# A change to a kernel

A Trainium2 kernel in Tile for eight cores. Each change is traced through the code before it is run; then its result is given, and at the end why.

## The inputs

From the reference program:

~~~python
kernel_name = 'mk_flamingo_gated_d1_seqx_r4_1268f4'
~~~

The reference program's inputs, by name, type and shape, before any split over the cores:

~~~text
x: bfloat16 [32, 112, 256]
ctx_1024: bfloat16 [32, 375, 256]
g_xattn: bfloat16 [1]
g_ffn: bfloat16 [1]
L0_xattn_ln_m_g: bfloat16 [256]
L0_xattn_ln_m_b: bfloat16 [256]
L0_xattn_ln_l_g: bfloat16 [256]
L0_xattn_ln_l_b: bfloat16 [256]
L0_xattn_Wq: bfloat16 [256, 1024]
L0_xattn_Wkv: bfloat16 [256, 2048]
L0_xattn_Wout: bfloat16 [1024, 256]
L0_ffn_gate_w: bfloat16 [256, 8]
L0_ffn_w1: bfloat16 [8, 256, 1024]
L0_ffn_b1: bfloat16 [8, 1024]
L0_ffn_w2: bfloat16 [8, 1024, 256]
L0_ffn_b2: bfloat16 [8, 256]
~~~

## The kernel

This version passes the check below.

~~~python
from contextlib import ExitStack
import concourse.bass as bass
import concourse.tile as tile
from concourse import mybir
F32 = mybir.dt.float32
BF = mybir.dt.bfloat16
U32 = mybir.dt.uint32
ALU = mybir.AluOpType
ACT = mybir.ActivationFunctionType
AX = mybir.AxisListType
PSUM = bass.MemoryType.PSUM
NB, LQ, LC, D = 4, 112, 375, 256
H, DH, INNER = 16, 64, 1024
E, F = 8, 1024
EPS = 1e-5
CORES = ("core_a", "core_b", "hbm")
def input_shard_spec():
    return {"x": (CORES, None, None), "ctx_1024": (CORES, None, None)}
def kernel(tc, ins, outs):
    nc = tc.nc
    x, ctx = ins["x"], ins["ctx_1024"]
    wq, wkv, wout = ins["L0_xattn_Wq"], ins["L0_xattn_Wkv"], ins["L0_xattn_Wout"]
    gate_w, w1, b1, w2, b2 = (ins["L0_ffn_" + k] for k in ("gate_w", "w1", "b1", "w2", "b2"))
    out = outs[0]
    with tc.sbuf_pool(name="const", bufs=1) as cp, ExitStack() as stack, \
            tc.tile_pool(name="psum", bufs=2, space=PSUM) as pp:
        wp = stack.enter_context(tc.sbuf_pool(name="work", bufs=2))
        ctx_sb = [cp.tile([125, 3, D], BF, name=f"ctx{b}") for b in range(NB)]
        x_sb = cp.tile([LQ, NB, D], BF, name="x_sb")
        wkv_sb = cp.tile([128, 2, 2 * INNER], BF, name="wkv_sb")
        wq_sb = cp.tile([128, 2, INNER], BF, name="wq_sb")
        wout_sb = cp.tile([128, 8, D], BF, name="wout_sb")
        lnv = cp.tile([8, 128], BF, name="lnv")
        gg = cp.tile([128, 2], BF, name="gg")
        w1_sb = [cp.tile([128, 2, F], BF, name=f"w1_{e}") for e in range(E)]
        w2_sb = [cp.tile([128, 8, D], BF, name=f"w2_{e}") for e in range(E)]
        gate_sb = cp.tile([128, 2, E], BF, name="gate_sb")
        b1r = cp.tile([64, 128], BF, name="b1r")
        b2_sb = cp.tile([E, D], BF, name="b2_sb")
        wkv_v = wkv[:, :].rearrange("(k p) n -> p k n", p=128)
        nc.sync.dma_start(out=ctx_sb[0][:], in_=ctx[0].rearrange("(c p) d -> p c d", p=125))
        nc.scalar.dma_start(out=x_sb[:], in_=x[:, :, :].rearrange("b p d -> p b d"))
        for i, n in enumerate(("ln_m_g", "ln_m_b", "ln_l_g", "ln_l_b")):
            nc.gpsimd.dma_start(out=lnv[2 * i:2 * i + 2, :],
                                in_=ins["L0_xattn_" + n][:].rearrange("(k p) -> k p", p=128))
        nc.sync.dma_start(out=wkv_sb[:, :, 0:INNER], in_=wkv_v[:, :, 0:INNER])
        nc.scalar.dma_start(out=wq_sb[:], in_=wq[:, :].rearrange("(k p) n -> p k n", p=128))
        nc.sync.dma_start(out=wkv_sb[:, :, INNER:], in_=wkv_v[:, :, INNER:])
        for b in range(1, NB):
            nc.sync.dma_start(out=ctx_sb[b][:], in_=ctx[b].rearrange("(c p) d -> p c d", p=125))
        nc.gpsimd.dma_start(out=gg[:, 0:1], in_=ins["g_xattn"][:].partition_broadcast(128))
        nc.gpsimd.dma_start(out=gg[:, 1:2], in_=ins["g_ffn"][:].partition_broadcast(128))
        nc.sync.dma_start(out=wout_sb[:], in_=wout[:, :].rearrange("(k p) n -> p k n", p=128))
        nc.gpsimd.dma_start(out=gate_sb[:], in_=gate_w[:, :].rearrange("(k p) e -> p k e", p=128))
        nc.gpsimd.dma_start(out=b1r[:], in_=b1[:, :].rearrange("e (f p) -> (e f) p", p=128))
        nc.gpsimd.dma_start(out=b2_sb[:], in_=b2[:, :])
        for e in range(E):
            nc.sync.dma_start(out=w1_sb[e][:], in_=w1[e].rearrange("(k p) n -> p k n", p=128))
            nc.sync.dma_start(out=w2_sb[e][:], in_=w2[e].rearrange("(k p) n -> p k n", p=128))
        ident = cp.tile([128, 128], BF, name="ident")
        nc.gpsimd.memset(ident[:], 1.0)
        nc.gpsimd.affine_select(out=ident[:], in_=ident[:], compare_op=ALU.is_equal, fill=0.0,
                                base=0, pattern=[[-1, 128]], channel_multiplier=1)
        mhalf = cp.tile([128, 4], F32, name="mhalf")
        nc.gpsimd.memset(mhalf[:], -0.5)
        mone = cp.tile([128, 1], F32, name="mone")
        nc.gpsimd.memset(mone[:], -1.0)
        iota8 = cp.tile([128, E], F32, name="iota8")
        nc.gpsimd.iota(iota8[:], pattern=[[1, E]], base=0, channel_multiplier=0,
                       allow_small_or_imprecise_dtypes=True)
        tg = cp.tile([128, 2], F32, name="tg")
        nc.scalar.activation(out=tg[:], in_=gg[:], func=ACT.Tanh)
        lng = cp.tile([128, 8], F32, name="lng")
        ps = pp.tile([128, 8], BF, name="mm", bufs=3)
        nc.tensor.transpose(ps[:], lnv[:], ident[0:8, 0:8])
        nc.vector.tensor_copy(out=lng[:], in_=ps[:])
        b1T = cp.tile([128, 64], F32, name="b1T")
        xT = cp.tile([128, 2, NB * LQ + 16], BF, name="xT")
        nc.gpsimd.memset(xT[:, :, NB * LQ:], 0.0)
        x1 = cp.tile([LQ, NB, D], F32, name="x1")
        wts = cp.tile([LQ, NB, E], F32, name="wts")
        wT = cp.tile([E, NB, LQ], BF, name="wT")
        rec = cp.tile([128, NB * H], F32, name="rec")
        KTa = wp.tile([128, NB, 8, 504], BF, name="KTa", bufs=1)
        QTa = wp.tile([128, NB, 8, LQ], BF, name="QTa", bufs=1)
        Va = wp.tile([125, NB, 4, H, DH + 1], BF, name="Va", bufs=1)
        KT, QT, V = ([t[:, b] for b in range(NB)] for t in (KTa, QTa, Va))
        nc.gpsimd.memset(KTa[:, :, :, 487:504], 0.0)
        nc.gpsimd.memset(Va[:, :, :, :, DH:DH + 1], 1.0)
        KS = [(0, 125), (125, 125), (250, 125), (375, 112)]
        def layer_stats(mv, src, j):
            st = wp.tile([128, 6], F32, name="bnst", bufs=4)
            p = src.shape[0]
            nc.vector.bn_stats(out=st[0:p, :], in_=src)
            nc.vector.bn_aggr(out=mv[0:p, j, :], in_=st[0:p, :])
        xnTs = {}
        def norm(b):
            mv = wp.tile([128, 4, 2], F32, name="mv")
            for c in range(3):
                layer_stats(mv, ctx_sb[b][:, c, :], c)
                yield
            layer_stats(mv, x_sb[:, b, :], 3)
            rs = wp.tile([128, 4], F32, name="rs")
            nc.gpsimd.tensor_scalar(out=rs[0:125, 0:3], in0=mv[0:125, 0:3, 1], scalar1=1.0, scalar2=EPS,
                                    op0=ALU.mult, op1=ALU.add)
            nc.gpsimd.tensor_scalar(out=rs[0:LQ, 3:4], in0=mv[0:LQ, 3:4, 1], scalar1=1.0 + EPS,
                                    scalar2=EPS * EPS, op0=ALU.mult, op1=ALU.add)
            nc.gpsimd.tensor_tensor(out=rs[0:125, 0:3], in0=rs[0:125, 0:3], in1=mhalf[0:125, 0:3], op=ALU.pow)
            nc.gpsimd.tensor_tensor(out=rs[0:LQ, 3:4], in0=rs[0:LQ, 3:4], in1=mhalf[0:LQ, 3:4], op=ALU.pow)
            yield
            xn = wp.tile([125, 4, D], BF, name="xn")
            for c in range(4):
                p = KS[c][1]
                src = ctx_sb[b][:, c, :] if c < 3 else x_sb[:, b, :]
                eng = nc.vector if b == 0 else nc.gpsimd
                eng.tensor_scalar(out=xn[0:p, c, :], in0=src, scalar1=mv[0:p, c, 0:1],
                                  scalar2=rs[0:p, c:c + 1], op0=ALU.subtract, op1=ALU.mult)
            yield
            yield
            pt = pp.tile([128, 2, 4, 128], BF, name="mm", bufs=3)
            for c in range(4):
                p = KS[c][1]
                for k in range(2):
                    nc.tensor.transpose(pt[:, k, c, 0:p], xn[0:p, c, k * 128:(k + 1) * 128], ident[0:p, 0:p])
            xnT = xnTs[b] = wp.tile([128, 2, 487], BF, name="xnT")
            for k in range(2):
                nc.scalar.activation(out=xnT[:, k, 0:LC].rearrange("p (c n) -> p c n", c=3), in_=pt[:, k, 0:3, 0:125],
                                     func=ACT.Identity, scale=lng[:, k:k + 1], bias=lng[:, 2 + k:3 + k])
                nc.vector.tensor_scalar(out=xnT[:, k, LC:487], in0=pt[:, k, 3, 0:LQ], scalar1=lng[:, 4 + k:5 + k],
                                        scalar2=lng[:, 6 + k:7 + k], op0=ALU.mult, op1=ALU.add)
            yield
        def proj_q(b, g):
            pq = pp.tile([128, 4, LQ], F32, name="mm", bufs=3)
            for j in range(4):
                i = 4 * g + j
                for k in range(2):
                    nc.tensor.matmul(pq[:, j, :], lhsT=wq_sb[:, k, i * 128:(i + 1) * 128], rhs=xnTs[b][:, k, LC:487],
                                     start=k == 0, stop=k == 1)
            nc.vector.tensor_copy(out=QT[b][:, 4 * g:4 * g + 4, :], in_=pq[:])
        def proj_k(b, i):
            pk = pp.tile([128, 512], F32, name="mm", bufs=3)
            for k in range(2):
                nc.tensor.matmul(pk[:, 0:487], lhsT=wkv_sb[:, k, i * 128:(i + 1) * 128], rhs=xnTs[b][:, k, :],
                                 start=k == 0, stop=k == 1)
            nc.vector.tensor_copy(out=KT[b][:, i, 0:487], in_=pk[:, 0:487])
        def proj_v(b, u):
            c, n = u // 2, u % 2
            s, p = KS[c]
            pv = pp.tile([128, 512], F32, name="mm", bufs=3)
            for k in range(2):
                nc.tensor.matmul(pv[0:p, :], lhsT=xnTs[b][:, k, s:s + p],
                                 rhs=wkv_sb[:, k, INNER + n * 512:INNER + (n + 1) * 512],
                                 start=k == 0, stop=k == 1)
            nc.scalar.copy(out=V[b][0:p, c, n * 8:(n + 1) * 8, 0:DH],
                           in_=pv[0:p, :].rearrange("p (h d) -> p h d", d=DH))
        def project(b):
            for i in range(8):
                if i % 4 == 0:
                    proj_q(b, i // 4)
                proj_k(b, i)
                proj_v(b, i)
                yield
        PT = [wp.tile([128, 2 * 448 + 16], BF, name=f"PT{i}", bufs=1) for i in range(3)]
        for t in PT:
            nc.gpsimd.memset(t[:, 896:], 0.0)
        osbs, pos = {}, {}
        def scores(b, i):
            psc = pp.tile([128, 2, 512], F32, name="s")
            for c in range(4):
                s, p = KS[c]
                for hh in range(2):
                    r = slice(hh * 64, hh * 64 + 64)
                    nc.tensor.matmul(psc[:, hh, c * LQ:(c + 1) * LQ], lhsT=KT[b][r, i, s:s + 128],
                                     rhs=QT[b][r, i, :], start=True, stop=True)
            nc.scalar.activation(out=PT[i % 3][:, 0:896].rearrange("p (h n) -> p h n", h=2), in_=psc[:, :, 0:448],
                                 func=ACT.Exp, scale=DH ** -0.5)
        def values(b, i):
            if i == 0:
                osbs[b] = wp.tile([LQ, H, DH], BF, name="osb")
            if i % 2 == 0:
                pos[b] = pp.tile([128, 4, DH + 1], F32, name="o", bufs=1)
            po, g = pos[b], i // 2
            for hh in range(2):
                h = 2 * i + hh
                for c in range(4):
                    p = KS[c][1]
                    o = hh * 448 + c * LQ
                    nc.tensor.matmul(po[:, h % 4, :], lhsT=PT[i % 3][0:p, o:o + 128], rhs=V[b][0:p, c, h, :],
                                     start=c == 0, stop=c == 3)
            if i % 2 == 1:
                rc = rec[0:LQ, b * H + 4 * g:b * H + 4 * g + 4]
                nc.vector.reciprocal(out=rc, in_=po[0:LQ, :, DH])
                nc.vector.tensor_tensor(out=osbs[b][:, 4 * g:4 * g + 4, :], in0=po[0:LQ, :, 0:DH],
                                        in1=rc.unsqueeze(2).to_broadcast([LQ, 4, DH]), op=ALU.mult)
        def after(b):
            pt = pp.tile([128, 8, LQ], BF, name="mm", bufs=3)
            of = osbs[b][:].rearrange("p h d -> p (h d)")
            for i in range(8):
                nc.tensor.transpose(pt[:, i, :], of[:, i * 128:(i + 1) * 128], ident[0:LQ, 0:LQ])
            oT = wp.tile([128, 8, LQ], BF, name="oT")
            nc.vector.tensor_copy(out=oT[:], in_=pt[:])
            yield
            pa = pp.tile([128, D], F32, name="mm", bufs=3)
            for i in range(8):
                nc.tensor.matmul(pa[0:LQ, :], lhsT=oT[:, i, :], rhs=wout_sb[:, i, :], start=i == 0, stop=i == 7)
            nc.vector.scalar_tensor_tensor(out=x1[:, b, :], in0=pa[0:LQ, :], scalar=tg[0:LQ, 0:1], in1=x_sb[:, b, :],
                                           op0=ALU.mult, op1=ALU.add)
            mv = wp.tile([128, 1, 2], F32, name="mv2")
            layer_stats(mv, x1[:, b, :], 0)
            rs = wp.tile([128, 1], F32, name="rs2")
            nc.gpsimd.tensor_scalar(out=rs[0:LQ, :], in0=mv[0:LQ, :, 1], scalar1=1.0, scalar2=EPS,
                                    op0=ALU.mult, op1=ALU.add)
            nc.gpsimd.tensor_tensor(out=rs[0:LQ, :], in0=rs[0:LQ, :], in1=mhalf[0:LQ, 0:1], op=ALU.pow)
            yield
            xf = wp.tile([LQ, D], F32, name="xf")
            nc.vector.tensor_scalar(out=xf[:], in0=x1[:, b, :], scalar1=mv[0:LQ, 0, 0:1], scalar2=rs[0:LQ, :],
                                    op0=ALU.subtract, op1=ALU.mult)
            hl = wp.tile([LQ, 2, D], BF, name="hl")
            nc.vector.tensor_copy(out=hl[:, 0, :], in_=xf[:])
            nc.vector.tensor_tensor(out=hl[:, 1, :], in0=xf[:], in1=hl[:, 0, :], op=ALU.subtract)
            yield
            pt = pp.tile([128, 2, 2, LQ], BF, name="mm", bufs=3)
            for j in range(2):
                for k in range(2):
                    nc.tensor.transpose(pt[:, j, k, :], hl[:, j, k * 128:(k + 1) * 128], ident[0:LQ, 0:LQ])
            lo = wp.tile([128, 2, LQ], BF, name="lo")
            nc.vector.tensor_copy(out=xT[:, :, b * LQ:(b + 1) * LQ], in_=pt[:, 0, :, :])
            nc.vector.tensor_copy(out=lo[:], in_=pt[:, 1, :, :])
            yield
            pl = pp.tile([128, E], F32, name="mm", bufs=3)
            n = 0
            for src in (xT[:, :, b * LQ:(b + 1) * LQ], lo[:]):
                for k in range(2):
                    nc.tensor.matmul(pl[0:LQ, :], lhsT=src[:, k, :], rhs=gate_sb[:, k, :], start=n == 0, stop=n == 3)
                    n += 1
            lg = wp.tile([LQ, E], F32, name="lg")
            nc.vector.tensor_copy(out=lg[:], in_=pl[0:LQ, :])
            mx = wp.tile([LQ, 8], F32, name="mx")
            ix = wp.tile([LQ, 8], U32, name="ix")
            ixf = wp.tile([LQ, 2], F32, name="ixf")
            nc.vector.max(out=mx[:], in_=lg[:])
            nc.vector.max_index(out=ix[:], in_max=mx[:], in_values=lg[:])
            nc.vector.tensor_copy(out=ixf[:], in_=ix[:, 0:2])
            wv = wp.tile([LQ, 2], F32, name="wv")
            nc.gpsimd.tensor_tensor(out=wv[:, 1:2], in0=mx[:, 1:2], in1=mx[:, 0:1], op=ALU.subtract)
            yield
            nc.scalar.activation(out=wv[:, 1:2], in_=wv[:, 1:2], func=ACT.Exp)
            nc.gpsimd.tensor_scalar(out=wv[:, 0:1], in0=wv[:, 1:2], scalar1=1.0, scalar2=None, op0=ALU.add)
            nc.gpsimd.tensor_tensor(out=wv[:, 0:1], in0=wv[:, 0:1], in1=mone[0:LQ, :], op=ALU.pow)
            nc.gpsimd.tensor_tensor(out=wv[:, 1:2], in0=wv[:, 1:2], in1=wv[:, 0:1], op=ALU.mult)
            t = wp.tile([LQ, E], F32, name="t8")
            nc.gpsimd.tensor_scalar(out=t[:], in0=iota8[0:LQ, :], scalar1=ixf[:, 0:1], scalar2=wv[:, 0:1],
                                    op0=ALU.is_equal, op1=ALU.mult)
            nc.gpsimd.tensor_scalar(out=wts[:, b, :], in0=iota8[0:LQ, :], scalar1=ixf[:, 1:2], scalar2=wv[:, 1:2],
                                    op0=ALU.is_equal, op1=ALU.mult)
            nc.gpsimd.tensor_tensor(out=wts[:, b, :], in0=wts[:, b, :], in1=t[:], op=ALU.add)
            wb = wp.tile([LQ, E], BF, name="wb")
            nc.gpsimd.tensor_copy(out=wb[:], in_=wts[:, b, :])
            yield
            pw = pp.tile([128, LQ], BF, name="mm", bufs=3)
            nc.tensor.transpose(pw[0:E, :], wb[:], ident[0:LQ, 0:LQ])
            nc.vector.tensor_copy(out=wT[:, b, :], in_=pw[0:E, :])
            yield
        def step(g):
            if g is not None:
                next(g, None)
        def drain(g):
            if g is not None:
                for _ in g:
                    pass
        if True:
            drain(norm(0))
            for i in range(8):
                if i % 4 == 0:
                    proj_q(0, i // 4)
                proj_v(0, i)
                if i == 7:
                    proj_k(0, 0)
            drain(norm(1))
            aft = None
            for b in range(NB):
                prj = project(b + 1) if b + 1 < NB else None
                nrm = norm(b + 2) if b + 2 < NB else None
                for i in range(8):
                    scores(b, i)
                    if b == 0 and i < 7:
                        proj_k(0, i + 1)
                    step(prj)
                    if i:
                        values(b, i - 1)
                    elif b:
                        values(b - 1, 7)
                        aft = after(b - 1)
                    step(nrm)
                    if i:
                        step(aft)
                drain(aft)
                drain(nrm)
                aft = None
            values(NB - 1, 7)
            drain(after(NB - 1))
        stack.close()
        wp = stack.enter_context(tc.sbuf_pool(name="work2", bufs=2, reuse_waits="tile"))
        pb = pp.tile([128, 64], BF, name="mm", bufs=3)
        nc.tensor.transpose(pb[:], b1r[:], ident[0:64, 0:64])
        nc.vector.tensor_copy(out=b1T[:], in_=pb[:])
        acc = cp.tile([LQ, NB, D], F32, name="acc")
        for b in range(NB):
            p2 = pp.tile([128, D], F32, name="mm", bufs=3)
            nc.tensor.matmul(p2[0:LQ, :], lhsT=wT[:, b, :], rhs=b2_sb[:], start=True, stop=True)
            nc.vector.tensor_copy(out=acc[:, b, :], in_=p2[0:LQ, :])
        for e in range(E):
            hT = wp.tile([128, 8, NB * LQ + 16], BF, name="hT")
            nc.gpsimd.memset(hT[:, :, NB * LQ:], 0.0)
            for f in range(8):
                ph = pp.tile([128, 2, 512], F32, name="s")
                for k in range(2):
                    nc.tensor.matmul(ph[:, 0, 0:NB * LQ], lhsT=w1_sb[e][:, k, f * 128:(f + 1) * 128],
                                     rhs=xT[:, k, 0:NB * LQ], start=k == 0, stop=k == 1)
                nc.scalar.activation(out=hT[:, f, 0:NB * LQ], in_=ph[:, 0, 0:NB * LQ], func=ACT.Gelu,
                                     bias=b1T[:, e * 8 + f:e * 8 + f + 1])
            for b in range(NB):
                py = pp.tile([128, D], F32, name="mm", bufs=3)
                for f in range(8):
                    nc.tensor.matmul(py[:], lhsT=hT[:, f, b * LQ:b * LQ + 128], rhs=w2_sb[e][:, f, :],
                                     start=f == 0, stop=f == 7)
                nc.vector.scalar_tensor_tensor(out=acc[:, b, :], in0=py[0:LQ, :], scalar=wts[:, b, e:e + 1],
                                               in1=acc[:, b, :], op0=ALU.mult, op1=ALU.add)
        mine = cp.tile([LQ, NB * D], BF, name="mine")
        every = wp.tile([LQ, 8, NB * D], BF, name="every", bufs=1)
        for b in range(NB):
            nc.vector.scalar_tensor_tensor(out=mine[:, b * D:(b + 1) * D], in0=acc[:, b, :], scalar=tg[0:LQ, 1:2],
                                           in1=x1[:, b, :], op0=ALU.mult, op1=ALU.add)
        with tc.collective(replica_groups=[list(range(8))], shared_outs=[every[:]], sems=1) as cc:
            (recv,) = cc.sems
            cc.remote_dma_broadcast_einops(every[:], mine[:], remote_sem=recv, repeat="R p f -> S p R f")
            cc.wait_inc(recv, 16, acquire=[every[:]])
        nc.sync.dma_start(out=out[:, :, :].rearrange("(r b) p d -> p r b d", r=8),
                          in_=every[:].rearrange("p r (b d) -> p r b d", d=D))
~~~

## The check

Each version is built for the chip and then run in the instruction-level simulator with its race detector on. The run must end, and the outputs must be finite and agree with the reference within bounds. A version can fail by a data race, a semaphore race, a deadlock, NaN or inf, wrong values, a read of memory that it has not written, or a refusal by the build. The simulator fills memory that was never written with NaN and refuses most reads of bytes that still belong to an earlier tile. Tile gives a tile its slot at its first write; tiles of one tag take their slots in the order in which the code first writes them, while other ready work may be reordered; a deadlock over slots is found when the kernel is built.

## Change 1, to the kernel above

~~~diff
--- before.py
+++ after.py
@@ -1,3 +1,4 @@
+import math
 from contextlib import ExitStack
 import concourse.bass as bass
 import concourse.tile as tile
@@ -5,6 +6,7 @@
 F32 = mybir.dt.float32
 BF = mybir.dt.bfloat16
 U32 = mybir.dt.uint32
+I32 = mybir.dt.int32
 ALU = mybir.AluOpType
 ACT = mybir.ActivationFunctionType
 AX = mybir.AxisListType
@@ -13,6 +15,7 @@
 H, DH, INNER = 16, 64, 1024
 E, F = 8, 1024
 EPS = 1e-5
+W = 2 * LQ
 CORES = ("core_a", "core_b", "hbm")
 def input_shard_spec():
     return {"x": (CORES, None, None), "ctx_1024": (CORES, None, None)}
@@ -24,6 +27,7 @@
     out = outs[0]
     with tc.sbuf_pool(name="const", bufs=1) as cp, ExitStack() as stack, \
             tc.tile_pool(name="psum", bufs=2, space=PSUM) as pp:
+        mp = stack.enter_context(tc.sbuf_pool(name="moe", bufs=1))
         wp = stack.enter_context(tc.sbuf_pool(name="work", bufs=2))
         ctx_sb = [cp.tile([125, 3, D], BF, name=f"ctx{b}") for b in range(NB)]
         x_sb = cp.tile([LQ, NB, D], BF, name="x_sb")
@@ -35,8 +39,10 @@
         w1_sb = [cp.tile([128, 2, F], BF, name=f"w1_{e}") for e in range(E)]
         w2_sb = [cp.tile([128, 8, D], BF, name=f"w2_{e}") for e in range(E)]
         gate_sb = cp.tile([128, 2, E], BF, name="gate_sb")
-        b1r = cp.tile([64, 128], BF, name="b1r")
-        b2_sb = cp.tile([E, D], BF, name="b2_sb")
+        b1_sb = cp.tile([128, F], BF, name="b1_sb")
+        nc.gpsimd.memset(b1_sb[:], 0.0)
+        b2_sb = cp.tile([128, D], BF, name="b2_sb")
+        nc.gpsimd.memset(b2_sb[:], 0.0)
         wkv_v = wkv[:, :].rearrange("(k p) n -> p k n", p=128)
         nc.sync.dma_start(out=ctx_sb[0][:], in_=ctx[0].rearrange("(c p) d -> p c d", p=125))
         nc.scalar.dma_start(out=x_sb[:], in_=x[:, :, :].rearrange("b p d -> p b d"))
@@ -52,8 +58,8 @@
         nc.gpsimd.dma_start(out=gg[:, 1:2], in_=ins["g_ffn"][:].partition_broadcast(128))
         nc.sync.dma_start(out=wout_sb[:], in_=wout[:, :].rearrange("(k p) n -> p k n", p=128))
         nc.gpsimd.dma_start(out=gate_sb[:], in_=gate_w[:, :].rearrange("(k p) e -> p k e", p=128))
-        nc.gpsimd.dma_start(out=b1r[:], in_=b1[:, :].rearrange("e (f p) -> (e f) p", p=128))
-        nc.gpsimd.dma_start(out=b2_sb[:], in_=b2[:, :])
+        nc.gpsimd.dma_start(out=b1_sb[0:E, :], in_=b1[:, :])
+        nc.gpsimd.dma_start(out=b2_sb[0:E, :], in_=b2[:, :])
         for e in range(E):
             nc.sync.dma_start(out=w1_sb[e][:], in_=w1[e].rearrange("(k p) n -> p k n", p=128))
             nc.sync.dma_start(out=w2_sb[e][:], in_=w2[e].rearrange("(k p) n -> p k n", p=128))
@@ -74,19 +80,39 @@
         ps = pp.tile([128, 8], BF, name="mm", bufs=3)
         nc.tensor.transpose(ps[:], lnv[:], ident[0:8, 0:8])
         nc.vector.tensor_copy(out=lng[:], in_=ps[:])
-        b1T = cp.tile([128, 64], F32, name="b1T")
-        xT = cp.tile([128, 2, NB * LQ + 16], BF, name="xT")
-        nc.gpsimd.memset(xT[:, :, NB * LQ:], 0.0)
+        iotaW = cp.tile([128, W], BF, name="iotaW")
+        nc.gpsimd.iota(iotaW[:], pattern=[[1, W]], base=1, channel_multiplier=0, allow_small_or_imprecise_dtypes=True)
+        iotaF = cp.tile([128, 2 * W], BF, name="iotaF")
+        nc.gpsimd.iota(iotaF[:], pattern=[[1, 2 * W]], base=-W, channel_multiplier=0,
+                       allow_small_or_imprecise_dtypes=True)
+        ones = cp.tile([LQ, 128], BF, name="ones")
+        nc.gpsimd.memset(ones[:], 1.0)
+        upper = cp.tile([LQ, LQ], BF, name="upper")
+        nc.gpsimd.memset(upper[:], 1.0)
+        nc.gpsimd.affine_select(out=upper[:], in_=upper[:], compare_op=ALU.is_gt, fill=0.0,
+                                base=0, pattern=[[1, LQ]], channel_multiplier=-1)
+        sel = cp.tile([128, E, W], BF, name="sel")
+        nc.gpsimd.memset(sel[:], 1.0)
+        nc.gpsimd.affine_select(out=sel[:], in_=sel[:], compare_op=ALU.is_equal, fill=0.0,
+                                base=0, pattern=[[-1, E], [0, W]], channel_multiplier=1)
+        euler = cp.tile([128, 1], F32, name="euler")
+        nc.gpsimd.memset(euler[:], math.e)
         x1 = cp.tile([LQ, NB, D], F32, name="x1")
-        wts = cp.tile([LQ, NB, E], F32, name="wts")
-        wT = cp.tile([E, NB, LQ], BF, name="wT")
+        hi = cp.tile([128, NB, D], BF, name="hi")
+        nc.gpsimd.memset(hi[:], 0.0)
+        grs = [cp.tile([128, E], F32, name=f"gr{b}") for b in range(NB)]
+        for t in grs:
+            nc.gpsimd.memset(t[:], 0.0)
+        ixf = cp.tile([LQ, NB, 2], F32, name="ixf")
+        wv = cp.tile([LQ, NB, 2], F32, name="wv")
+        mem = cp.tile([LQ, NB, 2, E], BF, name="mem")
         rec = cp.tile([128, NB * H], F32, name="rec")
-        KTa = wp.tile([128, NB, 8, 504], BF, name="KTa", bufs=1)
-        QTa = wp.tile([128, NB, 8, LQ], BF, name="QTa", bufs=1)
-        Va = wp.tile([125, NB, 4, H, DH + 1], BF, name="Va", bufs=1)
-        KT, QT, V = ([t[:, b] for b in range(NB)] for t in (KTa, QTa, Va))
-        nc.gpsimd.memset(KTa[:, :, :, 487:504], 0.0)
-        nc.gpsimd.memset(Va[:, :, :, :, DH:DH + 1], 1.0)
+        KT = [wp.tile([128, 8, 504], BF, name=f"KT{i}", bufs=1) for i in range(2)] * 2
+        QT = [wp.tile([128, 8, LQ], BF, name=f"QT{i}", bufs=1) for i in range(2)] * 2
+        V = [wp.tile([125, 4, H, DH + 1], BF, name=f"V{i}", bufs=1) for i in range(2)] * 2
+        for i in range(2):
+            nc.gpsimd.memset(KT[i][:, :, 487:504], 0.0)
+            nc.gpsimd.memset(V[i][:, :, :, DH:DH + 1], 1.0)
         KS = [(0, 125), (125, 125), (250, 125), (375, 112)]
         def layer_stats(mv, src, j):
             st = wp.tile([128, 6], F32, name="bnst", bufs=4)
@@ -122,7 +148,7 @@
                 p = KS[c][1]
                 for k in range(2):
                     nc.tensor.transpose(pt[:, k, c, 0:p], xn[0:p, c, k * 128:(k + 1) * 128], ident[0:p, 0:p])
-            xnT = xnTs[b] = wp.tile([128, 2, 487], BF, name="xnT")
+            xnT = xnTs[b] = wp.tile([128, 2, 487], BF, name=f"xnT{b}", bufs=1)
             for k in range(2):
                 nc.scalar.activation(out=xnT[:, k, 0:LC].rearrange("p (c n) -> p c n", c=3), in_=pt[:, k, 0:3, 0:125],
                                      func=ACT.Identity, scale=lng[:, k:k + 1], bias=lng[:, 2 + k:3 + k])
@@ -215,52 +241,123 @@
             xf = wp.tile([LQ, D], F32, name="xf")
             nc.vector.tensor_scalar(out=xf[:], in0=x1[:, b, :], scalar1=mv[0:LQ, 0, 0:1], scalar2=rs[0:LQ, :],
                                     op0=ALU.subtract, op1=ALU.mult)
-            hl = wp.tile([LQ, 2, D], BF, name="hl")
-            nc.vector.tensor_copy(out=hl[:, 0, :], in_=xf[:])
-            nc.vector.tensor_tensor(out=hl[:, 1, :], in0=xf[:], in1=hl[:, 0, :], op=ALU.subtract)
+            lo = wp.tile([LQ, D], BF, name="lo")
+            nc.vector.tensor_copy(out=hi[0:LQ, b, :], in_=xf[:])
+            nc.vector.tensor_tensor(out=lo[:], in0=xf[:], in1=hi[0:LQ, b, :], op=ALU.subtract)
             yield
             pt = pp.tile([128, 2, 2, LQ], BF, name="mm", bufs=3)
-            for j in range(2):
+            for j, src in enumerate((hi[0:LQ, b, :], lo[:])):
                 for k in range(2):
-                    nc.tensor.transpose(pt[:, j, k, :], hl[:, j, k * 128:(k + 1) * 128], ident[0:LQ, 0:LQ])
-            lo = wp.tile([128, 2, LQ], BF, name="lo")
-            nc.vector.tensor_copy(out=xT[:, :, b * LQ:(b + 1) * LQ], in_=pt[:, 0, :, :])
-            nc.vector.tensor_copy(out=lo[:], in_=pt[:, 1, :, :])
+                    nc.tensor.transpose(pt[:, j, k, :], src[:, k * 128:(k + 1) * 128], ident[0:LQ, 0:LQ])
+            xT = wp.tile([128, 2, 2, LQ], BF, name="xT")
+            nc.vector.tensor_copy(out=xT[:], in_=pt[:])
             yield
             pl = pp.tile([128, E], F32, name="mm", bufs=3)
-            n = 0
-            for src in (xT[:, :, b * LQ:(b + 1) * LQ], lo[:]):
-                for k in range(2):
-                    nc.tensor.matmul(pl[0:LQ, :], lhsT=src[:, k, :], rhs=gate_sb[:, k, :], start=n == 0, stop=n == 3)
-                    n += 1
+            for n in range(4):
+                nc.tensor.matmul(pl[0:LQ, :], lhsT=xT[:, n // 2, n % 2, :], rhs=gate_sb[:, n % 2, :],
+                                 start=n == 0, stop=n == 3)
             lg = wp.tile([LQ, E], F32, name="lg")
             nc.vector.tensor_copy(out=lg[:], in_=pl[0:LQ, :])
             mx = wp.tile([LQ, 8], F32, name="mx")
             ix = wp.tile([LQ, 8], U32, name="ix")
-            ixf = wp.tile([LQ, 2], F32, name="ixf")
             nc.vector.max(out=mx[:], in_=lg[:])
             nc.vector.max_index(out=ix[:], in_max=mx[:], in_values=lg[:])
-            nc.vector.tensor_copy(out=ixf[:], in_=ix[:, 0:2])
-            wv = wp.tile([LQ, 2], F32, name="wv")
-            nc.gpsimd.tensor_tensor(out=wv[:, 1:2], in0=mx[:, 1:2], in1=mx[:, 0:1], op=ALU.subtract)
-            yield
-            nc.scalar.activation(out=wv[:, 1:2], in_=wv[:, 1:2], func=ACT.Exp)
-            nc.gpsimd.tensor_scalar(out=wv[:, 0:1], in0=wv[:, 1:2], scalar1=1.0, scalar2=None, op0=ALU.add)
-            nc.gpsimd.tensor_tensor(out=wv[:, 0:1], in0=wv[:, 0:1], in1=mone[0:LQ, :], op=ALU.pow)
-            nc.gpsimd.tensor_tensor(out=wv[:, 1:2], in0=wv[:, 1:2], in1=wv[:, 0:1], op=ALU.mult)
-            t = wp.tile([LQ, E], F32, name="t8")
-            nc.gpsimd.tensor_scalar(out=t[:], in0=iota8[0:LQ, :], scalar1=ixf[:, 0:1], scalar2=wv[:, 0:1],
-                                    op0=ALU.is_equal, op1=ALU.mult)
-            nc.gpsimd.tensor_scalar(out=wts[:, b, :], in0=iota8[0:LQ, :], scalar1=ixf[:, 1:2], scalar2=wv[:, 1:2],
-                                    op0=ALU.is_equal, op1=ALU.mult)
-            nc.gpsimd.tensor_tensor(out=wts[:, b, :], in0=wts[:, b, :], in1=t[:], op=ALU.add)
-            wb = wp.tile([LQ, E], BF, name="wb")
-            nc.gpsimd.tensor_copy(out=wb[:], in_=wts[:, b, :])
-            yield
-            pw = pp.tile([128, LQ], BF, name="mm", bufs=3)
-            nc.tensor.transpose(pw[0:E, :], wb[:], ident[0:LQ, 0:LQ])
-            nc.vector.tensor_copy(out=wT[:, b, :], in_=pw[0:E, :])
-            yield
+            nc.vector.tensor_copy(out=ixf[:, b, :], in_=ix[:, 0:2])
+            w0, w1_ = wv[:, b, 0:1], wv[:, b, 1:2]
+            nc.gpsimd.tensor_tensor(out=w1_, in0=mx[:, 1:2], in1=mx[:, 0:1], op=ALU.subtract)
+            nc.gpsimd.tensor_tensor(out=w1_, in0=euler[0:LQ, :], in1=w1_, op=ALU.pow)
+            nc.gpsimd.tensor_scalar(out=w0, in0=w1_, scalar1=1.0, scalar2=None, op0=ALU.add)
+            nc.gpsimd.tensor_tensor(out=w0, in0=w0, in1=mone[0:LQ, :], op=ALU.pow)
+            nc.gpsimd.tensor_tensor(out=w1_, in0=w1_, in1=w0, op=ALU.mult)
+            yield
+            t = wp.tile([LQ, 2, E], BF, name="t8")
+            nc.vector.tensor_scalar(out=t[:, 0, :], in0=iota8[0:LQ, :], scalar1=ixf[:, b, 0:1], scalar2=None,
+                                    op0=ALU.is_equal)
+            nc.vector.tensor_scalar(out=t[:, 1, :], in0=iota8[0:LQ, :], scalar1=ixf[:, b, 0:1],
+                                    scalar2=-2.0 if b % 2 else 0.0, op0=ALU.is_gt, op1=ALU.add)
+            nc.vector.scalar_tensor_tensor(out=mem[:, b, 0, :], in0=iota8[0:LQ, :], scalar=ixf[:, b, 1:2],
+                                           in1=t[:, 0, :], op0=ALU.is_equal, op1=ALU.add)
+            nc.vector.scalar_tensor_tensor(out=mem[:, b, 1, :], in0=iota8[0:LQ, :], scalar=ixf[:, b, 1:2],
+                                           in1=t[:, 1, :], op0=ALU.is_gt, op1=ALU.add)
+            yield
+        shapes, starts, xgs, CTs = {}, {}, {}, {}
+        PE, SC, VE = nc.tensor, nc.scalar, nc.vector
+        ENG = mybir.EngineType
+        def route(g):
+            b0, b1_ = 2 * g, 2 * g + 1
+            pr = pp.tile([128, 3, 2, E], F32, name="mm", bufs=3)
+            for r, b in enumerate((b0, b1_)):
+                terms = [(upper, b, 0, slice(0, 1)), (upper, b, 0, slice(1, 2))]
+                if r:
+                    terms += [(ones, b0, 0, slice(0, 1)), (ones, b0, 0, slice(1, 2))]
+                terms += [(ones, b0, 1, slice(1, 2)), (ones, b1_, 1, slice(1, 2))]
+                for c in range(2):
+                    mine_ = [t for t in terms if t[3].start == c]
+                    for n, (st, bb, j, _) in enumerate(mine_):
+                        nc.tensor.matmul(pr[0:LQ, r, c, :], lhsT=st[:, 0:LQ], rhs=mem[:, bb, j, :],
+                                         start=n == 0, stop=n == len(mine_) - 1)
+            nc.tensor.matmul(pr[:, 2, :, :], lhsT=ones[:], rhs=mem[:, b0, :, :], start=True, stop=False)
+            nc.tensor.matmul(pr[:, 2, :, :], lhsT=ones[:], rhs=mem[:, b1_, :, :], start=False, stop=True)
+            cs = mp.tile([1, 2, E], I32, name="cs")
+            nc.vector.tensor_scalar(out=cs[:, 0, :], in0=pr[0:1, 2, 0, :], scalar1=1.0, scalar2=float(W),
+                                    op0=ALU.max, op1=ALU.min)
+            nc.vector.tensor_scalar(out=cs[:, 1, :], in0=pr[0:1, 2, 1, :], scalar1=float(W), scalar2=float(2 * W),
+                                    op0=ALU.add, op1=ALU.min)
+            pos = mp.tile([LQ, 2, 2], F32, name="pos")
+            junk = mp.tile([LQ, E], F32, name="junk")
+            for r, b in enumerate((b0, b1_)):
+                nc.vector.scalar_tensor_tensor(out=grs[b][0:LQ, :], in0=pr[0:LQ, r, 0, :], scalar=1.0, in1=mem[:, b, 0, :],
+                                               op0=ALU.add, op1=ALU.mult)
+            yield
+            for r, b in enumerate((b0, b1_)):
+                for j in range(2):
+                    nc.vector.scalar_tensor_tensor(out=junk[:], in0=iota8[0:LQ, :], scalar=ixf[:, b, j:j + 1],
+                                                   in1=pr[0:LQ, r, 1, :], op0=ALU.is_equal, op1=ALU.mult,
+                                                   accum_out=pos[:, r, j:j + 1])
+            G = mp.tile([128, 2, E, W], BF, name="G")
+            for r in range(2):
+                for e in range(E):
+                    nc.vector.tensor_scalar(out=G[:, r, e, :], in0=iotaW[:], scalar1=grs[2 * g + r][:, e:e + 1],
+                                            scalar2=None, op0=ALU.is_equal)
+                yield
+            _, vals = nc.values_load_multi_w_load_instructions(
+                cs[0:1, 0, :], engines=[ENG.PE, ENG.Activation, ENG.DVE], min_val=1, max_val=W,
+                skip_runtime_bounds_check_because="clamped on the vector engine")
+            _, starts[g] = nc.values_load_multi_w_load_instructions(
+                cs[0:1, 1, :], engines=[ENG.DVE], min_val=0, max_val=2 * W, skip_runtime_bounds_check_because="clamped on the vector engine")
+            sh = shapes[g] = []
+            for e in range(E):
+                regs = [q.shape_register(8 * g + e) for q in (PE, SC, VE)]
+                PE.move_shape([regs[0]], [[(1, vals[e])]])
+                SC.move_shape([regs[1]], [[(256, 4), (1, vals[e])]])
+                VE.move_shape([regs[2]], [[(256, 2), (1, vals[e])]])
+                sh.append(regs)
+            yield
+            xg = xgs[g] = mp.tile([128, E, 2, 256], BF, name="xg", bufs=2)
+            for e in range(E):
+                px = pp.tile([128, 2, 256], F32, name="mm", bufs=3)
+                for k in range(2):
+                    for r, b in enumerate((b0, b1_)):
+                        nc.tensor.matmul(px[:, k, 0:W].shape_from_register(sh[e][0]),
+                                         lhsT=hi[:, b, k * 128:(k + 1) * 128],
+                                         rhs=G[:, r, e, :].shape_from_register(sh[e][0]), start=r == 0, stop=r == 1)
+                nc.vector.tensor_copy(out=xg[:, e, :, 0:W].shape_from_register(sh[e][2]),
+                                      in_=px[:, :, 0:W].shape_from_register(sh[e][2]))
+                if e % 4 == 3:
+                    yield
+            CT = CTs[g] = mp.tile([LQ, 2, 4, LQ], BF, name="CT", bufs=2)
+            for r, b in enumerate((b0, b1_)):
+                ga = mp.tile([LQ, 2, 2 * W], BF, name="ga")
+                for j in range(2):
+                    nc.vector.tensor_scalar(out=ga[:, j, :], in0=iotaF[0:LQ, :], scalar1=pos[:, r, j:j + 1],
+                                            scalar2=wv[:, b, j:j + 1], op0=ALU.is_equal, op1=ALU.mult)
+                gw = mp.tile([LQ, 2 * W], BF, name="gw")
+                nc.vector.tensor_tensor(out=gw[:], in0=ga[:, 0, :], in1=ga[:, 1, :], op=ALU.add)
+                pc = pp.tile([128, 4, LQ], BF, name="mm", bufs=3)
+                for c in range(4):
+                    nc.tensor.transpose(pc[0:LQ, c, :], gw[:, c * LQ:(c + 1) * LQ], ident[0:LQ, 0:LQ])
+                nc.vector.tensor_copy(out=CT[:, r, :, :], in_=pc[0:LQ, :, :])
+                yield
         def step(g):
             if g is not None:
                 next(g, None)
@@ -277,7 +374,7 @@
                 if i == 7:
                     proj_k(0, 0)
             drain(norm(1))
-            aft = None
+            aft = pre = None
             for b in range(NB):
                 prj = project(b + 1) if b + 1 < NB else None
                 nrm = norm(b + 2) if b + 2 < NB else None
@@ -294,43 +391,82 @@
                     step(nrm)
                     if i:
                         step(aft)
+                        if b == 3:
+                            step(pre)
                 drain(aft)
                 drain(nrm)
+                if b == 2:
+                    pre = route(0)
                 aft = None
             values(NB - 1, 7)
-            drain(after(NB - 1))
+            drain(pre)
+            aft = after(NB - 1)
+        mine = cp.tile([LQ, NB * D], BF, name="mine")
+        def ffn1(g, e):
+            sh = shapes[g][e]
+            hT = mp.tile([128, 8, 256], BF, name="hT", bufs=2)
+            for q in range(2):
+                ph = pp.tile([128, 4, 256], F32, name="s")
+                for i in range(4):
+                    f = 4 * q + i
+                    fs = slice(f * 128, (f + 1) * 128)
+                    o = ph[:, i, 0:W].shape_from_register(sh[0])
+                    for k in range(2):
+                        nc.tensor.matmul(o, lhsT=w1_sb[e][:, k, fs],
+                                         rhs=xgs[g][:, e, k, 0:W].shape_from_register(sh[0]), start=k == 0, stop=False)
+                    nc.tensor.matmul(o, lhsT=b1_sb[:, fs], rhs=sel[:, e, :].shape_from_register(sh[0]),
+                                     start=False, stop=True)
+                nc.scalar.activation(out=hT[:, 4 * q:4 * q + 4, 0:W].shape_from_register(sh[1]),
+                                     in_=ph[:, :, 0:W].shape_from_register(sh[1]), func=ACT.Gelu)
+            return hT
+        def ffn2(g, e, hT, yT):
+            sh = shapes[g][e]
+            py = pp.tile([128, 2, 256], F32, name="mm", bufs=3)
+            for d in range(2):
+                ds_ = slice(d * 128, (d + 1) * 128)
+                o = py[:, d, 0:W].shape_from_register(sh[0])
+                for f in range(8):
+                    nc.tensor.matmul(o, lhsT=w2_sb[e][:, f, ds_], rhs=hT[:, f, 0:W].shape_from_register(sh[0]),
+                                     start=f == 0, stop=False)
+                nc.tensor.matmul(o, lhsT=b2_sb[:, ds_], rhs=sel[:, e, :].shape_from_register(sh[0]),
+                                 start=False, stop=True)
+            nc.vector.tensor_copy(out=yT[:, :, bass.ds(starts[g][e], W)], in_=py[:, :, 0:W])
+        def experts(g):
+            yT = mp.tile([128, 2, 3 * W], BF, name="yT", bufs=1)
+            prev = None
+            for e in range(E):
+                hT = ffn1(g, e)
+                if prev is not None:
+                    ffn2(g, e - 1, prev, yT)
+                prev = hT
+                yield
+            ffn2(g, E - 1, prev, yT)
+            pt = pp.tile([128, 4, 2, 128], BF, name="mm", bufs=3)
+            for c in range(4):
+                for d in range(2):
+                    nc.tensor.transpose(pt[0:LQ, c, d, :], yT[:, d, c * LQ:(c + 1) * LQ], ident[:])
+            ys = mp.tile([LQ, 4, D], BF, name="ys")
+            nc.vector.tensor_copy(out=ys[:, 0:2, :], in_=pt[0:LQ, 0:2, :, :].rearrange("p c d n -> p c (d n)"))
+            nc.scalar.copy(out=ys[:, 2:4, :], in_=pt[0:LQ, 2:4, :, :].rearrange("p c d n -> p c (d n)"))
+            for r in range(2):
+                b = 2 * g + r
+                po = pp.tile([128, D], F32, name="mm", bufs=3)
+                for c in range(4):
+                    nc.tensor.matmul(po[0:LQ, :], lhsT=CTs[g][:, r, c, :], rhs=ys[:, c, :], start=c == 0, stop=c == 3)
+                nc.vector.scalar_tensor_tensor(out=mine[:, b * D:(b + 1) * D], in0=po[0:LQ, :], scalar=tg[0:LQ, 1:2],
+                                               in1=x1[:, b, :], op0=ALU.mult, op1=ALU.add)
+            yield
+        ex = experts(0)
+        for _ in range(9):
+            step(aft)
+            step(ex)
+        drain(aft)
+        drain(ex)
+        drain(route(1))
+        drain(experts(1))
         stack.close()
         wp = stack.enter_context(tc.sbuf_pool(name="work2", bufs=2, reuse_waits="tile"))
-        pb = pp.tile([128, 64], BF, name="mm", bufs=3)
-        nc.tensor.transpose(pb[:], b1r[:], ident[0:64, 0:64])
-        nc.vector.tensor_copy(out=b1T[:], in_=pb[:])
-        acc = cp.tile([LQ, NB, D], F32, name="acc")
-        for b in range(NB):
-            p2 = pp.tile([128, D], F32, name="mm", bufs=3)
-            nc.tensor.matmul(p2[0:LQ, :], lhsT=wT[:, b, :], rhs=b2_sb[:], start=True, stop=True)
-            nc.vector.tensor_copy(out=acc[:, b, :], in_=p2[0:LQ, :])
-        for e in range(E):
-            hT = wp.tile([128, 8, NB * LQ + 16], BF, name="hT")
-            nc.gpsimd.memset(hT[:, :, NB * LQ:], 0.0)
-            for f in range(8):
-                ph = pp.tile([128, 2, 512], F32, name="s")
-                for k in range(2):
-                    nc.tensor.matmul(ph[:, 0, 0:NB * LQ], lhsT=w1_sb[e][:, k, f * 128:(f + 1) * 128],
-                                     rhs=xT[:, k, 0:NB * LQ], start=k == 0, stop=k == 1)
-                nc.scalar.activation(out=hT[:, f, 0:NB * LQ], in_=ph[:, 0, 0:NB * LQ], func=ACT.Gelu,
-                                     bias=b1T[:, e * 8 + f:e * 8 + f + 1])
-            for b in range(NB):
-                py = pp.tile([128, D], F32, name="mm", bufs=3)
-                for f in range(8):
-                    nc.tensor.matmul(py[:], lhsT=hT[:, f, b * LQ:b * LQ + 128], rhs=w2_sb[e][:, f, :],
-                                     start=f == 0, stop=f == 7)
-                nc.vector.scalar_tensor_tensor(out=acc[:, b, :], in0=py[0:LQ, :], scalar=wts[:, b, e:e + 1],
-                                               in1=acc[:, b, :], op0=ALU.mult, op1=ALU.add)
-        mine = cp.tile([LQ, NB * D], BF, name="mine")
         every = wp.tile([LQ, 8, NB * D], BF, name="every", bufs=1)
-        for b in range(NB):
-            nc.vector.scalar_tensor_tensor(out=mine[:, b * D:(b + 1) * D], in0=acc[:, b, :], scalar=tg[0:LQ, 1:2],
-                                           in1=x1[:, b, :], op0=ALU.mult, op1=ALU.add)
         with tc.collective(replica_groups=[list(range(8))], shared_outs=[every[:]], sems=1) as cc:
             (recv,) = cc.sems
             cc.remote_dma_broadcast_einops(every[:], mine[:], remote_sem=recv, repeat="R p f -> S p R f")
~~~

### Trace

1. The hunks in order.
 - Names: `math`, `I32`, `W = 2 * LQ` = 224.
 - Pool `mp` ("moe", bufs=1) opens before `wp`.
 - `b1r` becomes `b1_sb` [128,1024] and `b2_sb` becomes [128,256]; both are zeroed, then rows 0:8 are loaded.
 - New constants: `iotaW`, `iotaF`, `ones`, `upper`, `sel`, `euler`, `hi`, `grs`, `ixf`, `wv`, `mem`.
 - `KT`, `QT` and `V` go from four copies to two, indexed by b mod 2. `xnT` gets one slot per b.
 - `after` computes the gate weights with a Pool `pow` and builds `mem`.
 - `route(g)` is new: ranks, counts, register loads, shape registers, gather `xg`, combine matrix `CT`.
 - `ffn1`, `ffn2` and `experts` replace the dense expert loop, using PSUM tags "s" and "mm".
 - The broadcast at the end is unchanged.

2. Constants. `sel` keeps p - e == 0, so row e of block e is 1. `b1_sb` is zero outside rows 0:8, so `lhsT=b1_sb[:, fs]` against `sel[:, e, :]` adds b1[e]; b2 works alike. `upper` keeps col - row > 0, so `lhsT=upper` counts earlier tokens. `iotaW` holds 1..224 and `iotaF` holds -224..223, all exact in bf16. `hi` and each `grs` tile are zeroed on 128 partitions before rows 0:112 are written. Nothing in these operands is unwritten.

3. Does halving `V` overwrite live data? At loop b, i=0, `step(prj)` runs `proj_v(b+1, 0)` before `values(b - 1, 7)`, and both use the same `V` copy. u=0 gives c=0, n=0, heads 0 to 7. `values(b-1,7)` reads h = 14 and 15. u=1 (heads 8 to 15) is traced one trip later, at i=1. `KT` chunk 0 of b-1 was last read by `scores(b-1,0)`. The halving is sound, and the pad columns survive because projections write only 0:487 and 0:DH.

4. Routing numbers. `mem[:, b, 1, :]` is (e > ix0) + (e > ix1), less 2 for odd b. Over 112 tokens the odd image contributes -224, so the pair's sum is the exclusive prefix minus 224. `cs[:, 1, :]` adds W and gives starts 0..448. `pos` keeps the -224 offset, which `iotaF` matches. `grs` is the rank plus one on members and 0 elsewhere, so `G` is one-hot. A count is at most 224. In `pr`, each accumulation group ends before the next `start`, so cleared bits do no harm, as the Trainium skill's PSUM page describes. These values agree with a correct top-2 routing.

5. Are the inputs of `route(0)` ready? It is created after loop b=2, by which time `after(0)` and `after(1)` are drained. `route(1)` follows `drain(aft)` of `after(3)`. `cs` is rewritten only after the first loads. The local `pos` does not alter the outer dictionary `pos`. This closes.

6. PSUM banks and slots. "s" takes 2 x 2 banks, "mm" 3 and "o" 1, which makes 8. `ph` [128,4,256] F32 is 4 KiB, `pt` [128,4,2,128] BF is 2 KiB. `pr` is held across one yield of `route`; its last readers need only `pr`, `ixf` and `iota8`, so the slot returns. In `experts`, `hT` has two slots and `ffn2(e-1)` is traced before `hT` of e+1. No cycle appears.

7. SBUF space in bytes, small tiles padded to 32.
 - Const: activations and attention weights 24576, expert weights 65536, biases 2560, `sel` 3584, `x1` 4096, `hi` 2048, `mine` 2048, the rest 3168; about 107616.
 - Work: K, Q and V 36352, `xnT` 7808, `PT` 5472, `xn` 4096, `osb` 4096, `oT` 3584, `xf` 2048, `xT` 1792, `lo` 1024, small ones about 640; about 66912.
 - Moe: `xg` 16384, `hT` 8192, `G` 7168, `CT` 3584, `yT` 2688, `ys` 2048, `ga` 1792, `gw` 896, small 128; 42880.
 
 The sum is about 217408. The Trainium skill's SBUF page gives about 208 KiB (212992) usable of 224 KiB (229376). The sum is some 4.4 KB above the approximate figure and below the active size. A refusal for space is a real possibility; the exact limit and packing are not printed, so it stays open.

8. Register shapes in the gather. `px[:, k, 0:W]` is written with N = vals[e] columns, and the copy into `xg` reads through `sh[e][2]`, [(256,2),(1,vals[e])]. Strides match: `px` and `xg` both step 256 per k. Only written columns are read. This closes.

9. Register shapes in `ffn1`. `ph` is written per i with vals[e] columns. The Gelu reads [(256,4),(1,vals[e])] and writes `hT` in the same shape. The matmuls of `ffn2` read `hT[:, f, 0:W]` limited by `sh[0]`. This closes as well.

10. The reader in `ffn2`. Every matmul into `py` goes through `o = py[:, d, 0:W].shape_from_register(sh[0])`, the bias one included. For a count of 56, the average (448/8), columns 0:56 of each half are written. The evacuation is `nc.vector.tensor_copy(out=yT[:, :, bass.ds(starts[g][e], W)], in_=py[:, :, 0:W])`, with no shape register. It reads 0:224, so columns 56:224 of both halves are read without a write under this tile.

11. Does some line write that tail first? `py` is a fresh "mm" tile; that tag's three slots are shared with `px`, `pc`, `pt`, earlier `py` and others. No memset touches it, and `start` clears bits, not data. The tail holds an earlier tile's bytes. The counts of a pair sum to 448 over eight experts, so at least six experts have fewer than 224 columns; the read occurs for any input.

12. Would the values survive? Starts ascend, so expert e+1 overwrites the tail of e. Columns 0:448 of `yT` end valid, and only they are transposed. An empty expert is clamped to one column and overwritten, or starts at 448 and is never read. So the arithmetic tolerates the stale tail. The check, however, refuses the read itself when bytes still belong to an earlier tile, and later overwriting does not undo it.

13. Weighing. Routing, recycled attention buffers, PSUM and ordering hold. The strongest fault is the full-width read of `py` after writes of only vals[e] columns, met at `ffn2(0, 0, ...)`. It fails unless byte ownership follows the static slice instead of the bytes actually written. The space sum would stop the build earlier if the limit is exactly 208 KiB, but that figure is approximate. The forecast is a refused read of another tile's PSUM bytes.

Verdict before the run: it reads memory that it has not written, or goes out of bounds (chance of passing: 27 in 100).

### Result

The version was refused by the build.

~~~text
ValueError: Not enough space for pool "work" with 65.34375 kb per partition, max_allocated=0 in MemoryType.SB. There was 60.875 kb per partition left
Pool allocated at kernel.py:39
~~~

## Trying a fix

Step 7 of the trace found this fault: its 66912 bytes for pool "work" are exactly the message's 65.34375 kb. Only 60.875 kb, or 62336 bytes, is left, so 4576 bytes are missing. Dropping the second 8192-byte slot of `xg` supplies them, since `route(1)` follows `drain(ex)`.

~~~diff
--- before.py
+++ after.py
@@ -334,5 +334,5 @@
                 sh.append(regs)
             yield
-            xg = xgs[g] = mp.tile([128, E, 2, 256], BF, name="xg", bufs=2)
+            xg = xgs[g] = mp.tile([128, E, 2, 256], BF, name="xg", bufs=1)
             for e in range(E):
                 px = pp.tile([128, 2, 256], F32, name="mm", bufs=3)
~~~

Pool "moe" shrinks by 8192 bytes, leaving 70528 for the 66912 of "work", 3616 to spare. The one `xg` slot is rewritten only after the reads of `ffn1(0, e)`, all traced earlier, so no slot cycle appears. The space refusal may hide a second fault: `ffn2` reads `py[:, :, 0:W]` though its matmuls write only the counted columns. A refused read there is the likelier outcome. Chance of passing: 36 in 100.

The patched version read memory that it had not written, or went out of bounds.

~~~text
concourse.bass_interp.WorkerFailure: Worker process crashed during simulation: 1 (exit code 1), 2 (exit code 1), 3 (exit code 1), 4 (exit code 1), 5 (exit code 1), 6 (exit code 1), 7 (exit code 1), 8 (exit code 1)
Worker 1 raised RuntimeError: Attempt to read data for psum tensor mm_1902 (id: 155) accessed memory that's potentially conflicting with
- mm_1283 (line 167, id: 119)
- mm_1808 (line 356, id: 148)
~~~

### A second try, on top of the first

The run shows the first fault gone: the build accepted the pools, and the read it hid now shows. The message names no reading line. Its two other tiles are `pk` of `proj_k` (line 167) and `pc` of `route` (line 356), earlier tiles of tag "mm". The reader `mm_1902` is most likely `py` of `ffn2`, step 10's fault. All matmuls there write through `o`, which `sh[0]` narrows to the count, while the `tensor_copy` into `yT` reads `py[:, :, 0:W]`, 224 columns of each half. The tail still belongs to earlier tiles. A repair must make `py` own those columns. The shape in `sh[2]` steps 256, which does not fit the 672 of `yT`, so a memset before the matmuls is taken. The `px` and `ph` evacuations already carry the shape.

~~~diff
--- before.py
+++ after.py
@@ -423,4 +423,5 @@
             sh = shapes[g][e]
             py = pp.tile([128, 2, 256], F32, name="mm", bufs=3)
+            nc.vector.memset(py[:, :, 0:W], 0.0)
             for d in range(2):
                 ds_ = slice(d * 128, (d + 1) * 128)
~~~

The memset writes exactly the columns that the copy reads, and each `start` matmul overwrites its own, so the tails are zeros of `py` itself. Starts ascend, so later experts overwrite those zeros in `yT` columns 0:448. No space is added, and Tile orders memset, matmuls and copy. The memset also takes the slot earlier, in unchanged code order. Left open are the transposes of `yT` after register-placed writes and the race detector's view of the second group. Chance of passing: 77 in 100.

The patched version passed the check.

The run bears out both causes: the pools fit, and zeroing `py` removed the refused read, so `mm_1902` was `py`. The second try's claim that a repair must make `py` own those columns was too strict: a read of only the counted columns would also keep to bytes that `py` owns. Nothing was run on a chip. The patch cures both faults. It gives up the second `xg` slot, so the gather of `route(1)` waits for the readers of `xg` in `experts(0)`, and it adds a memset per `ffn2`. `xn` with `bufs=1` and two shared `xnT` slots would free 5952 bytes, an alternative.

## Why change 1 failed

Pools open at one time add up, and a build refuses the one that no longer fits. The Trainium skill's SBUF page gives the limit: 224 KiB active less 16 KiB for descriptors. Halving `KT`, `QT` and `V` saved 36352 B, which did not pay for "moe" (42880 B) beside "work" and two more `xnT` slots (3904 B) inside it. The passing kernel held larger K, Q and V tiles but had no "moe" pool: its `hT` came in "work2", after `stack.close()`.

The second rule is the simulator's: a new tile owns only the bytes written under it, so a static read that reaches past the columns counted by a register is, like most reads of such bytes, refused where the bytes there still belong to an earlier tile. It stood behind the build refusal. Before the change, `py` was written over its whole width by static matmuls. The stale tails were harmless to the result, since later experts overwrite them in `yT` or they lie past column 448. The memset therefore changes no output; it only makes the read one that the simulator accepts.

On a chip. The build refuses this version, so no program exists and nothing reaches a chip.

The trace in hindsight. Step 13 ranked the faults in the wrong order. Step 7 had the decisive sum, 217408 B, which exceeds 212992 B by 4416 B. It then called the limit approximate and compared with the 229376 B active size. The 16 KiB of descriptor scratch was not available to pools here, so an excess of more than 4 KB should not have stayed open. Its figure for "work" was exact to the byte; the shortage in the message is 4576 B, 160 B more than its sum gives against 208 KiB.

The build comes before any run, so a refusal for space holds whatever the simulator would later find.

Steps 10 to 12 hold. Once the pools fit, the simulator refused the read of a tile of tag "mm", and zeroing `py` alone made the patched version pass. The byte ownership that step 13 left open follows the bytes actually written, not the static slice.

To carry over. When a change opens a pool beside existing ones, add up the padded bytes of all pools alive together and hold them against about 208 KiB; a sum over it outranks any fault met only when the program runs. Such a fault still has to be mended, for it shows as soon as the build passes.
